# A change to a kernel

A Trainium2 kernel in raw Bass. Each change is traced through the code before it is run; then its result is given, and at the end why.

## The inputs

The reference program's inputs, by name, type and shape:

~~~text
r_user_rep: float32 [512, 512]
r_indices: int32 [512, 50]
L0_rec_item_embeddings: float32 [12500, 512]
L0_rec_W_fuse: float32 [1024, 512]
L0_rec_b_fuse: float32 [512]
L0_rec_W_proj: float32 [512, 12500]
L0_rec_b_proj: float32 [12500]
~~~

## The kernel

This version passes the check below. Parts that the changes do not touch are left out, as marked.

~~~python
from contextlib import ExitStack
import concourse.bass as bass
from concourse import mybir
P = 128
F32 = mybir.dt.float32
F32R = mybir.dt.float32r
BF16 = mybir.dt.bfloat16
I32 = mybir.dt.int32
ALU = mybir.AluOpType
ACT = mybir.ActivationFunctionType
AX_X = mybir.AxisListType.X
TILES = 4
HK = 4
CHUNK = 500
RESIDENT = 7
ROUNDS = 9
UNITS = 7
SLOTS = (11, 11, 17, 17)
LISTING = 2
LISTED = 7
SORTED = 24
RING = 9
USES = tuple(n + (t < LISTING) for t, n in enumerate(SLOTS))
START = tuple(sum(USES[:t]) for t in range(TILES))
HOME_AT = (2, 2, 2, 2)
LAPS_AT = (9, 8, 7, 7)
DVE_FIRST = 7
PE_FIRST = SLOTS[0] - DVE_FIRST
# ... lines 29 to 39 stand in the diff
    K = indices.shape[1] // TILES
    V = table.shape[0]
    CHUNKS = V // CHUNK
    LAST = V - 1
    COLUMNS = SORTED + K
    assert B == TILES * P and H == HK * P and V % CHUNK == 0 and CHUNKS == RESIDENT + 2 * ROUNDS
    assert max(SLOTS) + 2 < SORTED < K and AHEAD + 2 * (RESIDENT - 1) == SLOTS[-1] and SLOTS[0] + 2 + LISTED <= SORTED
# ... lines 47 to 49 left out
    out_dram = out.rearrange("(t p) v -> t p v", p=P)
    out_pairs = out.rearrange("(q s p) v -> s p q v", q=2, s=2, p=P)
    with ExitStack() as ctx:
        def sb(name, shape, dt=F32):
            return ctx.enter_context(nc.sbuf_tensor(name, shape, dt))
        def sem(name):
            return ctx.enter_context(nc.semaphore(name))
        w_hi = sb("w_hi", [P, 2 * UNITS, 2, CHUNK], F32R)
        w_lo = sb("w_lo", [P, 2 * UNITS, 2, CHUNK], F32R)
        w_raw = sb("w_raw", [P, 2, HK, CHUNK])
# ... lines 60 to 65 left out
        raws = [w_raw[:, 0, :, :], w_raw[:, 1, :, :]] + [
            early[:, a, :, :].rearrange("p k n -> p (k n)")[:, 0:HK * CHUNK].rearrange("p (k n) -> p k n", n=CHUNK)
            for a in range(2)]
        out_sb = sb("out_sb", [P, OUT_SLOTS, CHUNK])
        key_left = sb("key_left", [P, 2, K])
        key_sorted = sb("key_sorted", [P, SORTED])
        mask = sb("mask", [P, TILES, SORTED])
# ... lines 73 to 78 left out
        laps_i = sb("laps_i", [1, TILES], I32)
        n_left = sb("n_left", [P, TILES])
        too_many = sb("too_many", [P, LISTING])
        offset = sb("offset", [P, LISTING])
        list_row = sb("list_row", [P, LISTING], I32)
        list_sum = sb("list_sum", [P, LISTING, 3])
        token = sb("token", [P, 1])
        bf_col = sb("bf_col", [P, HK])
        ident = sb("ident", [P, P])
        with ExitStack() as first:
            def fb(name, shape, dt=F32):
                return first.enter_context(nc.sbuf_tensor(name, shape, dt))
            w0_hi = fb("w0_hi", [P, HK, CHUNK], F32R)
            w0_lo = fb("w0_lo", [P, HK, CHUNK], F32R)
            ring = fb("ring", [P, RING, H])
            home = fb("home", [P, H])
            total = fb("total", [P, H])
            last_rows = fb("last_rows", [P, H])
            wf_ret = fb("wf_ret", [P, HK, H])
            ret_t = fb("ret_t", [P, HK, P])
        with ExitStack() as lists:
            def lb(name, shape):
                return lists.enter_context(nc.sbuf_tensor(name, shape, BF16))
            spots = lb("spots", [P, LISTING, LISTED, P])
# ... lines 103 to 105 left out
            listing = lb("listing", [P, LISTING, LISTED, 4])
            spot = lb("spot", [P, LISTING, LISTED + 1])
            counts_b = lb("counts_b", [P, TILES])
            extras = lb("extras", [P, LISTING])
            ones = lb("ones", [P, 2])
        part_out = sb("part_out", [P, 2, 2, CHUNK])
        odd_sum = sb("odd_sum", [P, 2, CHUNK])
        first_bias = sb("first_bias", [P, 2, CHUNK])
# ... lines 114 to 117 left out
        t_sums = sb("t_sums", [P, 2, 2, CHUNK])
        kept_sums = [f_sum[:, :, 0:CHUNK], odd_sum[:, :, :]]
        pair_bias = [[t[:, j, 0:CHUNK] for j in range(2)] for t in (
            first_bias, s_sum[:, :, :].rearrange("p (a b) n -> p a (b n)", a=2))]
        pair_out = [part_out[:, 0, :, :], part_out[:, 1, :, :], out_sb[:, 0:2, :]]
# ... lines 123 to 128 stand in the diff
        bias_split = f_lo[:, TILES - 1, :, :].rearrange("p k n -> p (k n)")[:, 0:CHUNK]
        bias_pick = f_hi[:, TILES - 1, 0, 0:RESIDENT]
        kept = [ret_t[:, k, :] for k in range(HK)] + [out_sb[:, 2, j * P:(j + 1) * P] for j in range(2)]
        places = out_sb[:, 2, 2 * P:3 * P]
        places_i = ring[:, RING - 1, 0:P].bitcast(I32)
        fused_ps = banks[0:HK]
        total_ps = banks[4]
        wide_ps = banks[5:8]
        first_ps = wide_ps[2]
        offset_ps = wide_ps[0][:, 0:2 * LISTING]
# ... lines 139 to 144 stand in the diff
        wf_user_landed = [sem(f"wf_user_landed{k}") for k in range(HK)]
        wf_ret_landed = sem("wf_ret_landed")
        last_landed = sem("last_landed")
        bf_landed = sem("bf_landed")
        bias_rows_landed = sem("bias_rows_landed")
        bias_hi_ready = sem("bias_hi_ready")
        bias_lo_ready = sem("bias_lo_ready")
        w_landed = [[sem(f"w_landed{e}_{h}") for h in range(2)] for e in range(4)]
        bias_landed = [sem(f"bias_landed{c}") for c in range(RESIDENT)]
        out_stored = [sem(f"out_stored{s}") for s in range(OUT_SLOTS)]
        slot_landed = [sem(f"slot_landed{p}") for p in range(RING)]
# ... lines 156 to 161 left out
        packed = sem("packed")
# ... lines 163 to 169 left out
        dve_step = sem("dve_step")
# ... lines 171 to 175 left out
        n_left_ready = sem("n_left_ready")
        mask_ready = sem("mask_ready")
        kept_ready = sem("kept_ready")
        added = sem("added")
        home_added = sem("home_added")
        last_added = sem("last_added")
        slot_summed = sem("slot_summed")
        late_summed = sem("late_summed")
        user_fused = sem("user_fused")
        ret_turned = sem("ret_turned")
# ... lines 186 to 192 left out
        copied = sem("copied")
        seeded = sem("seeded")
# ... lines 195 to 214 left out
        pair_stored = [sem(f"pair_stored{s}") for s in range(OUT_SLOTS)]
        def raw_of(c):
            return c % 4
        def raw_uses(c):
            return c // 4 + 1
        def chunk_unit(of, c, k):
            if c == 0:
                return (w0_hi, w0_lo)[of][:, k:k + 2, :]
            return (w_hi, w_lo)[of][:, 2 * (c - 1) + k // 2, :, :]
        def chunk_rows(of, c, k):
            if c == 0:
                return (w0_hi, w0_lo)[of][:, k, :]
            return (w_hi, w_lo)[of][:, 2 * (c - 1) + k // 2, k % 2, :]
# ... lines 228 to 232 left out
            return raws[pair_raw(i, j)][:, 2 * k:2 * k + 2, :]
        def unit_place(i, u):
            return (2 * (RESIDENT - 1) + UNITS * (i % 2) + u) % (2 * UNITS)
        def unit(of, i, u):
# ... lines 237 to 242 stand in the diff
        def units_made(i, u):
            return UNITS * i + u + 1
        def pair_loads(i):
            return i // 2 + 1
        def static(t):
            return SLOTS[t] + 1
        def place(t, i):
            return (START[t] + i) % RING
        def slot_uses(t, i):
            return (START[t] + i) // RING + 1
        def last_add(t):
            return SLOTS[t] - 1 - PE_LAST if t == 1 else SLOTS[t] - 1
# ... lines 255 to 274 stand in the diff
                      .then_inc(w_landed[raw_of(c)][h], 16)
            def load_bias(c):
                sp.dma_start(bias[:, BIAS_AT[c]:BIAS_AT[c] + 1, 0:CHUNK],
                             bp_dram[:, c * CHUNK:(c + 1) * CHUNK].unsqueeze(1).to_broadcast([P, 1, CHUNK]))\
                  .then_inc(bias_landed[c], 16)
            def store(t, c):
                g = group_of(t, c)
                wait_copied(sp, g)
                sp.dma_start(out_dram[t, :, c * CHUNK:(c + 1) * CHUNK], out_sb[:, g % OUT_SLOTS, :])\
                  .then_inc(out_stored[g % OUT_SLOTS], 16)
            sp.dma_start(idx[:, 0:K], indices[:, 0:K]).then_inc(first_idx_landed, 16)
            for k in range(HK):
                sp.dma_start(wf_user[:, k, :], wf_dram[0, :, k, :]).then_inc(wf_user_landed[k], 16)
# ... lines 288 to 293 stand in the diff
                sp.dma_start(bias_rows[row:row + RESIDENT, :],
# ... lines 295 to 311 stand in the diff
                    load_bias(c)
            def load_block(i, k, j):
                sp.dma_start(b_block(i, k, j), w_proj[pair_chunk(i, j), :, 2 * k:2 * k + 2, :])\
# ... lines 315 to 319 left out
            def load_pair_bias(i):
                for j in range(2):
                    c = pair_chunk(i, j)
                    sp.dma_start(pair_bias[i % 2][j].unsqueeze(1),
                                 bp_dram[:, c * CHUNK:(c + 1) * CHUNK].unsqueeze(1).to_broadcast([P, 1, CHUNK]))\
                      .then_inc(pair_bias_landed[i % 2][j], 16)
            def store_pair(i, n):
# ... lines 327 to 329 left out
                sp.wait_ge(pair_evacuated, e + 1)
                sp.dma_start(out_pairs[half, :, :, c * CHUNK:(c + 1) * CHUNK], pair_out[e % OUT_SLOTS])\
                  .then_inc(pair_stored[e % OUT_SLOTS], 16)
# ... lines 333 to 338 left out
            sp.wait_ge(seeded, 2 * RESIDENT + 2)
            load_block(1, 0, 0)
            for c in range(RESIDENT):
                if c == 1:
                    sp.wait_ge(projected, group_of(TILES - 1, 0) + 1)
                    load_pair_bias(0)
                store(3, c)
                if c == 1:
                    sp.wait_ge(seeded, 2 * RESIDENT + 5)
# ... lines 348 to 350 left out
                if c == 4:
                    sp.wait_ge(seeded, 3 * RESIDENT)
                    load_block(1, 1, 1)
            sp.wait_ge(s_lo_ready, 2)
            load_pair_bias(1)
            for i in range(ROUNDS):
                if i + 2 < ROUNDS:
                    sp.wait_ge(unit_lo, units_made(i, B22))
# ... lines 359 to 367 left out
            for q in range(2):
                sp.wait_ge(last_evacuated, q + 1)
                c = CHUNKS - 1
                sp.dma_start(out_dram[2 * q, :, c * CHUNK:(c + 1) * CHUNK], pair_out[(4 * ROUNDS - 1) % OUT_SLOTS][:, q, :])\
                  .then_inc(last_stored, 16)
            for s in range(OUT_SLOTS):
                sp.wait_ge(out_stored[s], 16 * len(range(s, TILES * RESIDENT, OUT_SLOTS)))
                sp.wait_ge(pair_stored[s], 16 * len(range(s, 4 * ROUNDS - 1, OUT_SLOTS)))
            sp.wait_ge(last_stored, 32)
        @block.gpsimd
        def _(pool):
            nc.gpsimd.memset(ident[:], 0.0).then_inc(zeroed, 1)
            nc.gpsimd.memset(rows[:, :, COLUMNS:COLUMNS + 1], 0).then_inc(padded, 1)
            nc.gpsimd.memset(total[:], 0.0).then_inc(total_zeroed, 1)
# ... lines 382 to 384 left out
            nc.gpsimd.affine_select(out=ident[:], in_=ident[:], compare_op=ALU.not_equal, fill=1.0, base=0,
# ... lines 386 to 390 left out
            def place_free(t, i):
                q = START[t] + i - RING
                if q < 0:
# ... lines 394 to 402 stand in the diff
                else:
                    pool.wait_ge(added, adds_done(u, j))
            def gather_home(t):
                if t:
                    pool.wait_ge(home_added, t)
                gather(home[:], rows[:, t, 0:1]).then_inc(home_landed[t], 16)
            def more_laps(t):
# ... lines 410 to 412 left out
                laps = pool.value_load(laps_i[0:1, t:t + 1], min_val=2, max_val=COLUMNS - SLOTS[t])
                with pool.Fori(1, laps) as lap:
# ... lines 415 to 417 left out
                    gather(home[:], lap_row[:, t:t + 1], compute_op=ALU.add).then_inc(home_landed[t], 16)
            for t in range(TILES):
                for i in range(USES[t]):
                    if t == 0 and (i == 0 or (i + 1) % 8 == 0):
                        pool.wait_ge(rows_ready, (i + 1) // 8 + 1)
                    elif i == 0:
# ... lines 424 to 428 left out
                    if i == SLOTS[t]:
# ... lines 430 to 432 left out
                    gather(ring[:, place(t, i), :], list_row[:, t:t + 1] if i == SLOTS[t] else rows[:, t, i + 1:i + 2],
                           **skip).then_inc(slot_landed[place(t, i)], 16)
        @block.scalar
        def _(act):
            for k in range(HK):
                act.dma_start(user_t[:, k, :], user_dram[k]).then_inc(user_landed[k], 16)
            def split_hi(c, halves=(0, 1)):
                for h in halves:
                    act.wait_ge(w_landed[raw_of(c)][h], 16 * raw_uses(c))
                    nc.scalar.copy(chunk_unit(0, c, 2 * h), raws[raw_of(c)][:, 2 * h:2 * h + 2, :])\
                      .then_inc(hi_ready, 1)
            def keep(i):
                nc.scalar.activation(kept[i], ident[:], ACT.Copy, scale=mask[:, 0, DVE_FIRST + i + 1:DVE_FIRST + i + 2])\
                  .then_inc(kept_ready, 1)
            def mean(t):
                act.wait_ge(ret_turned, t + 1)
# ... lines 449 to 451 left out
                    nc.scalar.mul(ret_t[:, k, :], turn_bank(t)[:, k * P:(k + 1) * P], 1.0 / K).then_inc(ret_ready, 1)
            def share_last(t):
                act.wait_ge(n_left_ready, 1)
# ... lines 455 to 461 stand in the diff
                for n in parts:
                    act.wait_ge(fused, HK * t + n + 1)
                    nc.scalar.activation(f_hi[:, t, n, :], fused_ps[n][:, t * P:(t + 1) * P], ACT.Identity,
                                         bias=bf_col[:, n:n + 1]).then_inc(f_hi_ready, 1)
            def keep_last(j):
                act.wait_ge(mask_ready, 2)
                act.wait_ge(fused, HK)
                nc.scalar.activation(ret_t[:, j, :], ident[:], ACT.Copy,
                                     scale=mask[:, 1, last_add(1) + j + 2:last_add(1) + j + 3]).then_inc(kept_ready, 1)
            def copy_out(t, c):
                g = group_of(t, c)
                act.wait_ge(projected, g + 1)
                if g >= OUT_SLOTS:
# ... lines 475 to 489 stand in the diff
            act.wait_ge(ident_ready, 1)
            nc.scalar.copy(ident_b[:], ident[:]).then_inc(ident_b_ready, 1)
            act.wait_ge(mask_ready, 1)
            for i in range(PE_FIRST):
                keep(i)
            nc.scalar.copy(bias_pick, ident[:, 0:RESIDENT]).then_inc(bias_hi_ready, 1)
# ... lines 496 to 537 stand in the diff
            copy_out(1, RESIDENT - 1)
            fused_hi(2, (0, 1))
            seed(2, 1)
            fused_hi(2, (2, 3))
            seed(2, 2)
            for c in range(RESIDENT - 3):
                copy_out(2, c)
                seed(2, c + 3)
            copy_out(2, RESIDENT - 3)
# ... lines 547 to 550 left out
            def unit_hi_of(i, u):
                if u in (B11, B21):
                    act.wait_ge(pair_landed[pair_raw(i, 0)][u == B21], 16 * pair_loads(i))
                elif u == B22:
# ... lines 555 to 557 left out
                if i < 2:
                    if unit_place(i, u) < 2 * (RESIDENT - 1):
                        act.wait_ge(projected, group_of(TILES - 1, 1 + unit_place(i, u) // 2) + 1)
                elif u in (B21,):
                    act.wait_ge(c_done, i - 1)
                elif u in (T1, B22):
# ... lines 564 to 567 left out
            def keep_sum(i, n):
# ... lines 569 to 571 left out
                elif n == 2:
                    act.wait_ge(pair_evacuated, 4 * i + 1)
                elif n == 0 and i:
                    act.wait_ge(pair_evacuated, 4 * (i - 1) + 2)
                nc.scalar.copy(kept_sums[n % 2], a_ps[i % 2][:, :, 0:CHUNK]).then_inc(sum_kept, 1)
            def seed_b(i):
# ... lines 578 to 582 left out
                nc.scalar.copy(b_ps[:, :, 0:CHUNK], pair_bias[i % 2][1].unsqueeze(1).to_broadcast([P, 2, CHUNK]))\
                  .then_inc(b_seeded, 1)
            def seed_c(i):
# ... lines 586 to 590 left out
                nc.scalar.copy(c_ps[:, :, 0:CHUNK], pair_bias[i % 2][0].unsqueeze(1).to_broadcast([P, 2, CHUNK]))\
                  .then_inc(c_seeded, 1)
            unit_hi_of(0, B11)
            copy_out(2, RESIDENT - 2)
            seed(3, 0)
            mean(3)
            copy_out(2, RESIDENT - 1)
            fused_hi(3, (0, 1))
            seed(3, 1)
            fused_hi(3, (2, 3))
            seed(3, 2)
            s_hi_of(0)
            copy_out(3, 0)
            seed(3, 3)
            s_hi_of(1)
            copy_out(3, 1)
            seed(3, 4)
            unit_hi_of(0, T2)
            unit_hi_of(0, B21)
            copy_out(3, 2)
# ... lines 611 to 650 left out
        def _(dve):
# ... lines 652 to 656 left out
            def keys(a, b):
                here, raw = key[:, a:b], idx[:, a:b]
# ... lines 659 to 661 left out
            def number():
# ... lines 663 to 669 left out
                for t in range(LISTING):
                    m = nc.vector.tensor_copy(listing[:, t, :, 2], token[:].to_broadcast([P, LISTED]))
                then(m)
            def key_of(t):
                return key[:, t * K:(t + 1) * K] if t < LISTING else rows[:, t, SORTED:COLUMNS].bitcast(F32)
            def sort(t):
                src = key_of(t)
                for n in range(SORTED // 8):
                    top = key_sorted[:, 8 * n:8 * n + 8]
                    then(nc.vector.max(top, src))
                    if t == 0:
                        nc.vector.tensor_scalar(rows[:, t, 8 * n:8 * n + 8], top, -1.0, None, ALU.mult)\
# ... lines 682 to 685 left out
                if t:
                    nc.vector.tensor_scalar(rows[:, t, 0:SORTED], key_sorted[:], -1.0, None, ALU.mult)\
                      .then_inc(rows_ready, 1)
                nc.vector.tensor_scalar(mask[:, t, :], key_sorted[:], -float(LAST), None, ALU.is_gt)\
                  .then_inc(mask_ready, 1)
                nc.vector.tensor_scalar(lap_row[:, t:t + 1], key_sorted[:, static(t):static(t) + 1], -1.0, None, ALU.mult)\
                  .then_inc(lap_row_set[t], 1)
                if t < LISTING:
                    later_keys = key_sorted[:, static(t) + 1:static(t) + 1 + LISTED]
                    then(nc.vector.tensor_scalar(listing[:, t, :, 0], later_keys, -1.0, -float(LAST), ALU.mult, ALU.add))
                    then(nc.vector.scalar_tensor_tensor(listing[:, t, :, 1], later_keys, float(LAST),
                                                        listing[:, t, :, 0], ALU.add, ALU.add))
                nc.vector.tensor_scalar(rows[:, t, SORTED:COLUMNS], src, -1.0, None, ALU.mult)\
# ... lines 699 to 702 left out
            def count():
                then(nc.vector.tensor_scalar(flags, key[:], -float(LAST), None, ALU.is_gt))
                then(nc.vector.tensor_reduce(n_inner[:], flags.rearrange("p (t k) -> p t k", k=K), AX_X, ALU.add))
                nc.vector.tensor_copy(counts_b[:], n_inner[:]).then_inc(counted, 1)
                nc.vector.tensor_scalar(extras[:], n_inner[:, 0:LISTING], -float(static(0) + 1), 0.0, ALU.add, ALU.max)\
                  .then_inc(counted, 1)
                then(nc.vector.tensor_copy(rows[:, LISTING:TILES, SORTED:COLUMNS].bitcast(F32),
                                           key[:, LISTING * K:TILES * K].rearrange("p (t k) -> p t k", k=K)))
            def count_columns():
                first, rest = most[:, 0:LISTING], most[:, LISTING:TILES]
# ... lines 713 to 715 left out
                nc.vector.tensor_scalar(over[:, 0, LISTING:TILES], rest, base + 0.5, float(SORTED - base),
                                        ALU.is_gt, ALU.mult)
                then(nc.vector.tensor_scalar(over[:, 0, 0:LISTING], first, static(0) + 1 + LISTED + 0.5, None, ALU.is_gt))
                nc.vector.tensor_scalar(over[:, 1, LISTING:TILES], rest, SORTED + 0.5, float(K), ALU.is_gt, ALU.mult)
                then(nc.vector.scalar_tensor_tensor(too_many[:], offset_ps[:, LISTING:2 * LISTING], P + 0.5,
                                                    over[:, 0, 0:LISTING], ALU.is_gt, ALU.max))
                nc.vector.scalar_tensor_tensor(offset[:], too_many[:], FAR, offset_ps[:, 0:LISTING], ALU.mult, ALU.add)
                nc.vector.tensor_scalar(first, too_many[:], float(COLUMNS - static(0) - 1), float(static(0) + 1),
                                        ALU.mult, ALU.add)
                then(nc.vector.scalar_tensor_tensor(rest, over[:, 0, LISTING:TILES], float(base),
                                                    over[:, 1, LISTING:TILES], ALU.add, ALU.add))
                nc.vector.tensor_scalar(laps_i[:, 0:LISTING], most[0:1, 0:LISTING], float(SLOTS[0]), None, ALU.subtract)\
                  .then_inc(laps_ready, 1)
                nc.vector.tensor_scalar(laps_i[:, LISTING:TILES], most[0:1, LISTING:TILES], float(SLOTS[-1]), None,
                                        ALU.subtract).then_inc(laps_ready, 1)
            def count_left():
                then(nc.vector.tensor_tensor(taken[:, 1, :], n_inner[:], most[:], ALU.min))
                then(nc.vector.tensor_scalar(taken[:, 0, :], n_inner[:], 1.0, None, ALU.max))
                for a, b in ((0, LISTING), (LISTING, TILES)):
                    m = nc.vector.scalar_tensor_tensor(taken[:, 1, a:b], taken[:, 1, a:b], float(static(a)),
                                                       taken[:, 0, a:b], ALU.max, ALU.subtract)
# ... lines 737 to 744 stand in the diff
                nc.vector.tensor_tensor(spots[:, t, :, :], places_b[:].unsqueeze(1).to_broadcast([P, LISTED, P]),
# ... lines 746 to 752 stand in the diff
            def list_taken(t):
                if t:
                    dve.wait_ge(fused, HK)
                nc.vector.tensor_scalar(ret_t[:, PE_LAST, :] if t else kept[PE_FIRST], places, list_sum[:, t, 2:3],
                                        None, ALU.is_equal).then_inc(list_kept, 1)
# ... lines 758 to 766 stand in the diff
                    dve.wait_ge(home_added, t + 1)
                else:
                    dve.wait_ge(added, adds_done(t, i - 1))
                if i == last_add(t):
# ... lines 771 to 788 stand in the diff
                      .then_inc(lap_row_set[t], 1)
                dve.wait_ge(home_landed[t], laps * 16)
                nc.vector.tensor_tensor(total_ps[:] if t else total[:], total_ps[:], home[:], ALU.add).then_inc(home_added, 1)
            def split_lo(c, halves=(0, 1)):
                for h in halves:
                    dve.wait_ge(hi_ready, 2 * c + h + 1)
                    raw, hi, lo = raws[raw_of(c)], chunk_unit(0, c, 2 * h), chunk_unit(1, c, 2 * h)
                    for k in range(2):
                        m = nc.vector.tensor_tensor(lo[:, k, :], raw[:, 2 * h + k, :], hi[:, k, :].bitcast(F32),
                                                    ALU.subtract)
                    m.then_inc(lo_ready, 1)
            def bias_lo():
                dve.wait_ge(bias_hi_ready, 3)
                nc.vector.tensor_tensor(bias_split[LO_ROW:LO_ROW + RESIDENT, :], bias_rows[LO_ROW:LO_ROW + RESIDENT, :],
                                        bias_split[LO_ROW:LO_ROW + RESIDENT, :].bitcast(F32), ALU.subtract)\
                  .then_inc(bias_lo_ready, 1)
            def fused_lo(t, parts=range(HK)):
                for n in parts:
                    dve.wait_ge(f_hi_ready, HK * t + n + 1)
                    nc.vector.scalar_tensor_tensor(f_lo[:, t, n, :], fused_ps[n][:, t * P:(t + 1) * P],
                                                   bf_col[:, n:n + 1], f_hi[:, t, n, :].bitcast(F32),
                                                   ALU.add, ALU.subtract).then_inc(f_ready, 1)
            def add_pair(t, i):
                add(t, i)
                add(t, i + 1)
            def f_of(a, k):
                return f_sum[:, a, 2 * k * P:2 * (k + 1) * P]
            def f_total(q):
                dve.wait_ge(f_ready, HK * (2 * q + 2))
                if q == 0:
                    dve.wait_ge(ret_turned, TILES)
                nc.vector.tensor_tensor(f_sum[:, :, :].rearrange("p a n -> p (a n)"),
                                        f_hi[:, 2 * q:2 * q + 2, :, :].rearrange("p t k n -> p (t k n)").bitcast(F32),
                                        f_lo[:, 2 * q:2 * q + 2, :, :].rearrange("p t k n -> p (t k n)").bitcast(F32),
                                        ALU.add).then_inc(f_summed, 1)
            def s_start(q):
# ... lines 825 to 827 left out
                nc.vector.tensor_tensor(s_sum[:, 0, :], f_of(1, 0), f_of(1, 1), ALU.add).then_inc(s_step, 1)
# ... lines 829 to 841 left out
            def t_sum(i, n):
                here, there = [t_sums[:, x, :, :] for x in range(2)]
                if n == 1:
# ... lines 845 to 848 left out
                    m = nc.vector.tensor_tensor(here, b_block(i, 0, 1), b_block(i, 0, 0), ALU.subtract)
                elif n == 2:
# ... lines 851 to 854 left out
                    m = nc.vector.tensor_tensor(there, b_block(i, 1, 1), here, ALU.subtract)
                elif n == 3:
# ... lines 857 to 866 left out
            def evacuate_pair(i, n):
# ... lines 868 to 872 left out
                elif n == 1:
# ... lines 874 to 876 left out
                elif n == 2:
                    dve.wait_ge(a_done, 4 * i + 4)
                    ps, with_it = a_ps[i % 2], pair_bias[i % 2][0].unsqueeze(1).to_broadcast([P, 2, CHUNK])
# ... lines 880 to 882 left out
                if e >= OUT_SLOTS:
                    dve.wait_ge(pair_stored[e % OUT_SLOTS], 16 * (e // OUT_SLOTS))
                elif e == 2:
                    for s in range(2):
# ... lines 887 to 892 stand in the diff
            sort(0)
            dve.wait_ge(idx_landed, 16)
            keys(K, TILES * K)
            count()
            sort(1)
# ... lines 898 to 923 stand in the diff
            add(1, 2)
            add(1, 3)
            split_lo(3)
            add(1, 4)
            add(1, 5)
            split_lo(4)
            add(1, 6)
            add(1, 7)
# ... lines 932 to 947 stand in the diff
                        add(t + 1, AHEAD + 2 * c)
                        add(t + 1, AHEAD + 2 * c + 1)
                        if AHEAD + 2 * c + 1 == HOME_AFTER[t + 1]:
# ... lines 951 to 953 left out
                    elif t == 1:
# ... lines 955 to 957 left out
                if t == 1:
                    fused_lo(2)
                    add_pair(3, 2)
                    add(3, 4)
# ... lines 962 to 1016 left out
            dve.wait_ge(pair_stored[e % OUT_SLOTS], 16 * (e // OUT_SLOTS))
            for q in range(2):
                dve.wait_ge(last_done, q + 1)
                nc.vector.tensor_tensor(pair_out[e % OUT_SLOTS][:, q, :], b_ps[:, q, 0:CHUNK], kept_sums[1][:, q, :],
                                        ALU.add).then_inc(last_evacuated, 1)
        @block.tensor
        def _(pe):
# ... lines 1024 to 1029 left out
                return m
            def sum_in(rows_in, taken, first=False, last=False, ps=first_ps):
                for k in range(HK):
                    m = nc.tensor.matmul(ps[:, k * P:(k + 1) * P], rows_in[:, k * P:(k + 1) * P], taken,
# ... lines 1034 to 1040 stand in the diff
                        pe.wait_ge(kept_ready, PE_FIRST + j + 1)
                    else:
                        pe.wait_ge(list_kept, 2)
                    pe.wait_ge(slot_landed[place(1, i)], 16 * slot_uses(1, i))
                    sum_in(ring[:, place(1, i), :], ret_t[:, j, :], first=(j == 0), ps=turn_bank(1)).then_inc(late_summed, 1)
            def turn_sum(t):
                if t == 1:
                    turn_slots()
# ... lines 1049 to 1055 stand in the diff
                m.then_inc(ret_turned, 1)
            def fuse(t):
                if t == 0:
                    pe.wait_ge(wf_ret_landed, 16)
                for n in range(HK):
                    for k in range(HK):
                        if n == 0:
                            pe.wait_ge(ret_ready, HK * t + k + 1)
                        m = nc.tensor.matmul(fused_ps[n][:, t * P:(t + 1) * P], wf_ret[:, k, n * P:(n + 1) * P],
                                             ret_t[:, k, :], start=False, stop=(k == HK - 1), skip_group_check=True)
                    m.then_inc(fused, 1)
            def project(t, c, ps, first=False, halfway=None, on_bias=False):
                for k in range(HK):
# ... lines 1069 to 1072 left out
                    if first:
                        pe.wait_ge(f_ready, HK * t + k + 1)
                    hi, lo = chunk_rows(0, c, k), chunk_rows(1, c, k)
                    for f, w in ((f_hi, hi), (f_hi, lo), (f_lo, hi)):
                        m = nc.tensor.matmul(ps[:, 0:CHUNK], f[:, t, k, :], w, start=False,
                                             stop=(f is f_lo and k == HK - 1), skip_group_check=on_bias)
                m.then_inc(projected, 1)
# ... lines 1080 to 1086 stand in the diff
                    pe.wait_ge(bias_lo_ready, 1)
                    pe.wait_ge(listed, LISTING)
                if t == 0:
                    nc.tensor.matmul(group_bank(t, c)[:, 0:CHUNK],
                                     bias_pick[:, c:c + 1].to_broadcast([P, P]),
                                     bias_split, start=True, stop=False)
                project(t, c, group_bank(t, c), first=(c == 0), halfway=halfway, on_bias=(t > 0))
            def sum_slot(i):
                if i < SLOTS[0]:
                    pe.wait_ge(kept_ready, i - DVE_FIRST + 1)
# ... lines 1097 to 1109 stand in the diff
            pe.wait_ge(counted, 2)
            for t in range(TILES):
                nc.tensor.matmul(first_ps[:, t * P:(t + 1) * P], counts_b[:, t:t + 1].to_broadcast([P, P]), ident_b[:],
                                 start=True, stop=True)
            pe.wait_ge(places_ready, 2)
            nc.tensor.matmul(offset_ps[:, 0:LISTING], later[:], extras[:], start=True, stop=True)
            nc.tensor.matmul(offset_ps[:, LISTING:2 * LISTING], ones[:, 0:1].to_broadcast([P, P]), extras[:],
# ... lines 1117 to 1134 stand in the diff
                    if halfway is not None:
                        fuse(halfway)
            def block_product(i, u, ps, rows_of, start=False, stop=False, pairs=range(2)):
                pe.wait_ge(unit_lo, units_made(i, u))
                for q in pairs:
                    for k in range(2):
                        f, f_rest = rows_of(q, k)
                        hi, lo = unit(0, i, u)[:, k, :], unit(1, i, u)[:, k, :]
                        nc.tensor.matmul(ps[:, q, 0:CHUNK], f, hi, start=start and k == 0, stop=False,
                                         skip_group_check=True)
                        nc.tensor.matmul(ps[:, q, 0:CHUNK], f, lo, start=False, stop=False, skip_group_check=True)
                        m = nc.tensor.matmul(ps[:, q, 0:CHUNK], f_rest, hi, start=False, stop=stop and k == 1,
# ... lines 1147 to 1152 left out
            wait_copied(pe, group_of(TILES - 1, RESIDENT - 4))
            for i in range(ROUNDS):
# ... lines 1155 to 1157 left out
                elif i >= 2:
# ... lines 1159 to 1163 left out
                else:
                    project_resident(TILES - 1, RESIDENT - 1)
# ... lines 1166 to 1179 left out
def kernel(**inputs):
# ... lines 1181 to 1187 left out
    laid = {
# ... lines 1189 to 1194 left out
        "w_proj": w_proj.reshape(HK, P, -1, CHUNK).transpose(2, 1, 0, 3),
# ... lines 1196 to 1206 left out
~~~

## The check

Each version is built for the chip and then run in the instruction-level simulator with its race detector on. The run must end, and the outputs must be finite and agree with the reference within bounds. A version can fail by a data race, a semaphore race, a deadlock, NaN or inf, wrong values, a read of memory that it has not written, or a refusal by the build. The simulator fills memory that was never written with NaN and refuses most reads of bytes that still belong to an earlier tile. The race detector takes semaphore waits and drains, with what follows from them, as order. Queue order serves between TensorE's matmuls and transposes, except in the row-tile case below; on another engine it does not order a compute instruction's write after an earlier compute instruction's read, whatever the distance. It also counts as data races, when nothing orders them, two engines on one PSUM bank and 32-partition quadrant, reads included; two matmuls from different row tiles of one tiling mode into one bank and quadrant; and two Pool instructions in which different Q7 cores both read or both write the same 16 partitions, the cores being counted from each operand's start partition. A wait on an engine's compute instruction covers its earlier compute instructions. Most reads of SBUF or PSUM bytes last written under another tensor's name are refused, padding included.

## Change 1, to the kernel above

~~~diff
--- before.py
+++ after.py
@@ -29,11 +29,12 @@
 PE_LAST = 0
 AHEAD = 5
 TURN_EVERY = RESIDENT + 1
-HOME_AFTER = (0, 7, 6, 6)
+HOME_AFTER = (6, 7, 6, 6)
 FAR = 1024.0
 OUT_SLOTS = 3
 BIAS_AT = (4, 5, 6, 7, 0, 2, 3)
 LO_ROW = 32
+WARM = 16
 GATE = 9
 def retrieval_scores(nc, user_t_in, indices, table, w_fuse, b_fuse, last_item, w_proj, b_proj, out):
     H, B = user_t_in.shape
@@ -123,6 +124,7 @@
         pairs_ps = [ctx.enter_context(nc.psum_tensor(f"pair{i}", [P, 2, 512], F32)) for i in range(4)]
         banks = [pairs_ps[i // 2][:, i % 2, :] for i in range(8)]
         idx = out_sb[:, 0, 0:TILES * K].bitcast(I32)
+        warm = w_hi[:, 2 * UNITS - 1, :, :].rearrange("p k n -> p (k n)")
         key = out_sb[:, 0, TILES * K:2 * TILES * K]
         flags = out_sb[:, 1, 0:TILES * K]
         bias_rows = total[:, 0:CHUNK]
@@ -139,6 +141,7 @@
         list_ps = wide_ps[1][:, 0:3 * LISTING].rearrange("p (t a) -> p t a", a=3)
         b_ps, c_ps = pairs_ps[0], pairs_ps[1]
         a_ps = pairs_ps[2:4]
+        warm_ready = sem("warm_ready")
         first_idx_landed = sem("first_idx_landed")
         idx_landed = sem("idx_landed")
         user_landed = [sem(f"user_landed{k}") for k in range(HK)]
@@ -237,6 +240,7 @@
             return (w_hi, w_lo)[of][:, unit_place(i, u), :, :]
         B11, T2, B21, T3, T1, T4, B22 = range(UNITS)
         LAST_GROUP = TILES * RESIDENT - 1
+        LATE = RESIDENT - 1
         def unit_source(i, u):
             return {B11: b_block(i, 0, 0), B21: b_block(i, 1, 0), B22: b_block(i, 1, 1), T3: b_block(i, 0, 1),
                     T1: t_sums[:, 0, :, :], T2: t_sums[:, 1, :, :], T4: t_sums[:, 1, :, :]}[u]
@@ -255,20 +259,30 @@
         def adds_done(t, i):
             return (DVE_FIRST if t else 0) + sum(last_add(u) + 1 for u in range(1, t)) + i + 1
         def turn_bank(t):
+            if t == 1:
+                return wide_ps[LATE % 3]
             return wide_ps[(TURN_EVERY * t - 1) % 3] if t else first_ps
         def group_bank(t, c):
             if group_of(t, c) == LAST_GROUP:
                 return wide_ps[1]
+            if t < 2 and c == LATE:
+                return wide_ps[(TURN_EVERY + LATE - 1 + t) % 3]
+            if t == 1:
+                return wide_ps[(LATE + 1 + c) % 3]
             return wide_ps[(TURN_EVERY * t + c) % 3]
         def group_of(t, c):
+            if t < 2 and c == LATE:
+                return 2 * LATE + t
+            if t == 1:
+                return LATE + c
             return RESIDENT * t + c
         def wait_copied(engine, g):
             engine.wait_ge(copied, g + 1)
         block = ctx.enter_context(nc.Block())
         @block.sync
         def _(sp):
-            def load_chunk(c):
-                for h in range(2):
+            def load_chunk(c, halves=(0, 1)):
+                for h in halves:
                     if c >= 4:
                         sp.wait_ge(lo_ready, 2 * (c - 4) + h + 1)
                     sp.dma_start(raws[raw_of(c)][:, 2 * h:2 * h + 2, :], w_proj[c, :, 2 * h:2 * h + 2, :])\
@@ -288,6 +302,7 @@
                 if k == 0:
                     sp.dma_start(idx[:, K:TILES * K], indices[:, K:TILES * K]).then_inc(idx_landed, 16)
             sp.dma_start(last_rows[:], last_item.to_broadcast([P, H])).then_inc(last_landed, 16)
+            sp.wait_ge(slot_landed[place(0, 0)], 16)
             load_chunk(0)
             sp.wait_ge(total_zeroed, 1)
             for row in (0, LO_ROW):
@@ -295,17 +310,19 @@
                              b_proj[0:RESIDENT * CHUNK].rearrange("(c n) -> c n", n=CHUNK))\
                   .then_inc(bias_rows_landed, 16)
             sp.dma_start(bf_col[:], b_fuse).then_inc(bf_landed, 16)
-            load_chunk(1)
+            load_chunk(1, (0,))
             sp.dma_start(wf_ret[:], wf_dram[1]).then_inc(wf_ret_landed, 16)
+            load_chunk(1, (1,))
             sp.wait_ge(user_fused, 1)
             sp.wait_ge(slot_landed[place(0, GATE)], 16 * slot_uses(0, GATE))
-            for c in range(2, RESIDENT):
+            for c in range(2, LATE):
                 load_chunk(c)
-            sp.wait_ge(w_landed[raw_of(RESIDENT - 1)][1], 16 * raw_uses(RESIDENT - 1))
+            sp.wait_ge(slot_landed[place(1, 7)], 16 * slot_uses(1, 7))
             for c in range(RESIDENT):
                 if BIAS_AT[c] >= HK:
                     sp.wait_ge(lo_ready, 2 * 4)
                     load_bias(c)
+            load_chunk(LATE)
             for c in range(RESIDENT):
                 if BIAS_AT[c] < HK:
                     sp.wait_ge(lo_ready, 2 * RESIDENT)
@@ -394,9 +411,7 @@
                     return
                 u = max(u for u in range(TILES) if START[u] <= q)
                 j = q - START[u]
-                if u == 0 and j == SLOTS[0]:
-                    pool.wait_ge(ret_turned, 1)
-                elif u == 0 and j >= DVE_FIRST:
+                if u == 0 and j >= DVE_FIRST:
                     pool.wait_ge(slot_summed, j - DVE_FIRST + 1)
                 elif j > last_add(u):
                     pool.wait_ge(late_summed, j - last_add(u))
@@ -455,7 +470,7 @@
                 act.wait_ge(last_landed, 16)
                 if t == 1:
                     act.wait_ge(home_added, 1)
-                else:
+                elif t > 1:
                     act.wait_ge(added, adds_done(t - 1, last_add(t - 1)))
                 nc.scalar.activation(total_ps[:], last_rows[:], ACT.Copy, scale=n_left[:, t:t + 1]).then_inc(last_added, 1)
             def fused_hi(t, parts=range(HK)):
@@ -475,15 +490,22 @@
                     act.wait_ge(out_stored[g % OUT_SLOTS], 16 * (g // OUT_SLOTS))
                 nc.scalar.copy(out_sb[:, g % OUT_SLOTS, :], group_bank(t, c)[:, 0:CHUNK]).then_inc(copied, 1)
             def store_first(c):
-                act.wait_ge(copied, c + 1)
-                act.dma_start(out_dram[0, :, c * CHUNK:(c + 1) * CHUNK], out_sb[:, c % OUT_SLOTS, :])\
-                  .then_inc(out_stored[c % OUT_SLOTS], 16)
+                g = group_of(0, c)
+                act.wait_ge(copied, g + 1)
+                act.dma_start(out_dram[0, :, c * CHUNK:(c + 1) * CHUNK], out_sb[:, g % OUT_SLOTS, :])\
+                  .then_inc(out_stored[g % OUT_SLOTS], 16)
             def seed(t, c):
                 act.wait_ge(bias_landed[c], 16)
                 if c == 2:
                     act.wait_ge(ret_ready, HK * (t + 1))
                 elif group_of(t, c) == LAST_GROUP:
                     act.wait_ge(copied, LAST_GROUP - 1)
+                elif t == 1 and c < LATE:
+                    act.wait_ge(copied, group_of(1, c - 3) + 1 if c > 2 else group_of(0, LATE - 2 + c) + 1)
+                elif t == 1:
+                    act.wait_ge(copied, group_of(1, LATE - 2) + 1)
+                elif t == 2 and c == 0:
+                    act.wait_ge(copied, group_of(0, LATE) + 1)
                 else:
                     act.wait_ge(copied, group_of(t, c - 3) + 1 if c > 2 else group_of(t - 1, RESIDENT - 2 + c) + 1)
                 nc.scalar.copy(group_bank(t, c)[:, 0:CHUNK], bias[:, BIAS_AT[c], 0:CHUNK]).then_inc(seeded, 1)
@@ -496,42 +518,46 @@
             act.wait_ge(bias_hi_ready, 1)
             nc.scalar.copy(bias_pick[LO_ROW:LO_ROW + RESIDENT, :],
                            ident[LO_ROW:LO_ROW + RESIDENT, LO_ROW:LO_ROW + RESIDENT]).then_inc(bias_hi_ready, 1)
+            share_last(0)
             act.wait_ge(bias_rows_landed, 32)
             nc.scalar.copy(bias_split, bias_rows).then_inc(bias_hi_ready, 1)
             act.wait_ge(packed, LISTING)
             split_hi(0)
-            split_hi(1)
+            split_hi(1, (0,))
             share_last(1)
             mean(0)
-            split_hi(2, (0,))
+            split_hi(1, (1,))
             act.wait_ge(bf_landed, 16)
             fused_hi(0)
-            split_hi(2, (1,))
+            split_hi(2)
             split_hi(3)
-            for c in range(RESIDENT):
-                if c == RESIDENT - 1:
+            for c in range(LATE):
+                if c == LATE - 1:
                     share_last(2)
                     mean(1)
                 copy_out(0, c)
-                if c < PE_LAST:
-                    keep_last(c)
                 store_first(c)
                 if c == 2:
                     split_hi(5)
                 elif c in (0, 1):
                     split_hi(4, (c,))
-                elif c in (3, 4):
-                    split_hi(6, (c - 3,))
             seed(1, 0)
             fused_hi(1, (0, 1))
             seed(1, 1)
             fused_hi(1, (2, 3))
             seed(1, 2)
-            for c in range(RESIDENT - 3):
+            split_hi(LATE, (0,))
+            for c in range(LATE - 3):
                 copy_out(1, c)
                 seed(1, c + 3)
-            copy_out(1, RESIDENT - 3)
-            copy_out(1, RESIDENT - 2)
+                if c == 0:
+                    split_hi(LATE, (1,))
+            copy_out(1, LATE - 3)
+            copy_out(1, LATE - 2)
+            seed(1, LATE)
+            copy_out(1, LATE - 1)
+            copy_out(0, LATE)
+            store_first(LATE)
             seed(2, 0)
             share_last(3)
             mean(2)
@@ -737,8 +763,6 @@
                 then(m)
                 nc.vector.scalar_tensor_tensor(n_left[:], taken[:, 1, :], float(K), most[:], ALU.add, ALU.subtract)\
                   .then_inc(n_left_ready, 1)
-                dve.wait_ge(n_left_ready, 1)
-                dve.wait_ge(last_landed, 16)
             def list_spots(t):
                 then(nc.vector.scalar_tensor_tensor(spot[:, t, 0:LISTED], places[:, 0:LISTED], offset[:, t:t + 1],
                                                     mask[:, t, static(t) + 1:static(t) + 1 + LISTED], ALU.add, ALU.mult))
@@ -746,7 +770,7 @@
                                         spot[:, t, 0:LISTED].unsqueeze(2).to_broadcast([P, LISTED, P]), ALU.is_equal)\
                   .then_inc(spots_ready, 1)
             def list_rows(t):
-                dve.wait_ge(packed, t + 1)
+                dve.wait_ge(packed, LISTING)
                 then(nc.vector.tensor_copy(list_sum[:, t, :], list_ps[:, t, :]))
                 nc.vector.scalar_tensor_tensor(list_row[:, t:t + 1], list_sum[:, t, 0:1], float(LAST), list_sum[:, t, 1:2],
                                                ALU.add, ALU.subtract).then_inc(listed, 1)
@@ -758,9 +782,6 @@
             def add(t, i):
                 here = ring[:, place(t, i), :]
                 dve.wait_ge(slot_landed[place(t, i)], 16 * slot_uses(t, i))
-                if t == 0 and i == 0:
-                    nc.vector.tensor_scalar(total_ps[:], here, mask[:, 0, 1:2], None, ALU.mult).then_inc(added, 1)
-                    return
                 if i == 0:
                     dve.wait_ge(last_added, t + 1)
                 elif t and i == HOME_AFTER[t] + 1:
@@ -771,18 +792,13 @@
                     dve.wait_ge(ret_turned, t)
                 nc.vector.scalar_tensor_tensor(total[:] if i == last_add(t) else total_ps[:], here,
                                                mask[:, t, i + 1:i + 2], total_ps[:], ALU.mult, ALU.add).then_inc(added, 1)
-            def add_last():
-                dve.wait_ge(added, adds_done(0, DVE_FIRST - 1))
-                nc.vector.scalar_tensor_tensor(total_ps[:], last_rows[:], n_left[:, 0:1], total_ps[:], ALU.mult, ALU.add)\
-                  .then_inc(last_added, 1)
             def add_home(t):
                 if t == 0:
                     dve.wait_ge(padded, 1)
                 laps = dve.value_load(laps_i[0:1, t:t + 1], min_val=2, max_val=COLUMNS - SLOTS[t])
+                dve.wait_ge(added, adds_done(t, HOME_AFTER[t]))
                 if t == 0:
-                    dve.wait_ge(last_added, 1)
-                else:
-                    dve.wait_ge(added, adds_done(t, HOME_AFTER[t]))
+                    dve.wait_ge(bias_lo_ready, 1)
                 with dve.Fori(1, laps) as lap:
                     dve.wait_ge(home_landed[t], lap * 16 + 16)
                     nc.vector.tensor_copy(lap_row[:, t:t + 1], rows[:, t, bass.ds(lap + static(t), 1)])\
@@ -887,6 +903,7 @@
                         dve.wait_ge(out_stored[s], 16 * len(range(s, TILES * RESIDENT, OUT_SLOTS)))
                 nc.vector.tensor_tensor(pair_out[e % OUT_SLOTS], ps[:, :, 0:CHUNK], with_it, ALU.add)\
                   .then_inc(pair_evacuated, 1)
+            nc.vector.memset(warm[:, 0:2 * P].bitcast(F32), 1.0).then_inc(warm_ready, 1)
             number()
             dve.wait_ge(first_idx_landed, 16)
             keys(0, K)
@@ -898,26 +915,25 @@
             sort(2)
             count_columns()
             list_spots(0)
+            count_left()
+            list_spots(1)
             for i in range(4):
                 add(0, i)
             list_rows(0)
             list_taken(0)
-            list_spots(1)
             for i in range(4, DVE_FIRST):
                 add(0, i)
-            count_left()
-            add_last()
             bias_lo()
-            dve.wait_ge(bias_lo_ready, 1)
             dve.wait_ge(laps_ready, 2)
             add_home(0)
             split_lo(0)
             list_rows(1)
-            split_lo(1)
             fused_lo(0, (0,))
+            split_lo(1, (0,))
             fused_lo(0, (1,))
             add(1, 0)
             fused_lo(0, (2, 3))
+            split_lo(1, (1,))
             add(1, 1)
             list_taken(1)
             split_lo(2)
@@ -932,16 +948,16 @@
             split_lo(5, (0,))
             add_home(1)
             split_lo(5, (1,))
-            split_lo(6, (0,))
             for i in range(8, last_add(1) + 1):
                 add(1, i)
-            split_lo(6, (1,))
             add_pair(2, 0)
             add(2, 2)
             fused_lo(1, (0, 1))
             add(2, 3)
             fused_lo(1, (2, 3))
+            split_lo(LATE, (0,))
             add(2, 4)
+            split_lo(LATE, (1,))
             for t in (1, 2):
                 for c in range(RESIDENT):
                     if c < RESIDENT - 1:
@@ -1034,7 +1050,7 @@
                                          start=(first and k == 0), stop=last, skip_group_check=True)
                 return m
             def turn_slots():
-                wait_copied(pe, group_of(0, RESIDENT - 3))
+                wait_copied(pe, group_of(0, LATE - 3))
                 for j in range(PE_LAST + 1):
                     i = last_add(1) + 1 + j
                     if j < PE_LAST:
@@ -1049,7 +1065,7 @@
                     pe.wait_ge(added, adds_done(1, last_add(1)))
                     sum_in(total[:], ident[:], last=True, ps=turn_bank(1)).then_inc(ret_turned, 1)
                     return
-                wait_copied(pe, group_of(t - 1, RESIDENT - 3))
+                wait_copied(pe, group_of(t - 1, LATE - 1 if t == 2 else RESIDENT - 3))
                 pe.wait_ge(added, adds_done(t, last_add(t)))
                 for k in range(HK):
                     m = nc.tensor.transpose(turn_bank(t)[:, k * P:(k + 1) * P], total[:, k * P:(k + 1) * P], ident[:])
@@ -1080,7 +1096,7 @@
             def project_resident(t, c, halfway=None):
                 g = group_of(t, c)
                 if t:
-                    pe.wait_ge(seeded, g - RESIDENT + 1)
+                    pe.wait_ge(seeded, RESIDENT * (t - 1) + c + 1)
                 elif g >= 3:
                     wait_copied(pe, g - 3)
                 if g == 0:
@@ -1097,13 +1113,16 @@
                 else:
                     pe.wait_ge(list_kept, 1)
                 pe.wait_ge(slot_landed[place(0, i)], 16 * slot_uses(0, i))
-                return sum_in(ring[:, place(0, i), :], kept[i - DVE_FIRST], first=(i == DVE_FIRST), last=(i == SLOTS[0]))
+                return sum_in(ring[:, place(0, i), :], kept[i - DVE_FIRST], first=(i == DVE_FIRST))
             def pack_list(t):
                 pe.wait_ge(spots_ready, t + 1)
                 for j in range(LISTED):
                     m = nc.tensor.matmul(list_ps[:, t, :], spots[:, t, j, :], listing[:, t, j, 0:3],
                                          start=(j == 0), stop=(j == LISTED - 1), skip_group_check=True)
                 m.then_inc(packed, 1)
+            pe.wait_ge(warm_ready, 1)
+            for x in range(WARM):
+                nc.tensor.matmul(total_ps[:, 0:2 * P], warm[:, 0:P], warm[:, 0:2 * P], start=True, stop=True)
             user_part(0)
             pe.wait_ge(ident_ready, 1)
             pe.wait_ge(ident_b_ready, 1)
@@ -1117,18 +1136,24 @@
                              start=True, stop=True).then_inc(counts_moved, 1)
             user_part(1)
             user_part(2)
-            pack_list(0)
             user_part(3).then_inc(user_fused, 1)
-            pack_list(1)
+            for t in range(LISTING):
+                pack_list(t)
             pe.wait_ge(laps_ready, 2)
             for i in range(DVE_FIRST, USES[0]):
-                if i == SLOTS[0]:
-                    pe.wait_ge(home_added, 1)
-                    sum_in(total[:], ident[:])
-                m = sum_slot(i)
-                m.then_inc(slot_summed if i < SLOTS[0] else ret_turned, 1)
+                sum_slot(i).then_inc(slot_summed, 1)
+            pe.wait_ge(home_added, 1)
+            sum_in(total[:], ident[:], last=True).then_inc(ret_turned, 1)
             fuse(0)
-            for t in range(TILES):
+            for c in range(LATE):
+                project_resident(0, c, 1 if c == LATE - 1 else None)
+            fuse(1)
+            for c in range(LATE):
+                project_resident(1, c)
+            project_resident(0, LATE)
+            project_resident(1, LATE, 2)
+            fuse(2)
+            for t in range(2, TILES):
                 for c in range(RESIDENT - (t == TILES - 1)):
                     halfway = t + 1 if c == RESIDENT - 1 else None
                     project_resident(t, c, halfway)
~~~

### Trace

1. Hunks in order.
- `HOME_AFTER[0]` goes from 0 to 6; `WARM = 16`; `warm` views `w_hi` slot 13; new `warm_ready`; `LATE = 6`.
- `turn_bank`, `group_bank`, `group_of`: groups become (0,0..5)=0..5, (1,0..5)=6..11, (0,6)=12, (1,6)=13.
- SP: chunk 0 waits for ring slot 0; chunk 1 is split; chunk 6 moves after the first biases, behind `slot_landed[place(1, 7)]`.
- Pool `place_free`: the `ret_turned` case is dropped.
- ACT: `share_last(0)` is new; `seed` waits, `store_first` and the group order change.
- DVE: `add_last` and the special `add(0, 0)` are removed; `count_left` moves early; `list_rows` waits for `packed >= 2`; new memset of `warm`.
- PE: 16 warm matmuls into `total_ps`; the `total` sum comes last; new projection order.

2. Is the warm operand legal? `nc.vector.memset(warm[:, 0:2 * P].bitcast(F32), 1.0)` writes 256 columns under the name `w_hi`, and `pe.wait_ge(warm_ready, 1)` precedes the reads. The matmul reads them as F32R into 256 fp32 columns of bank 4, which fits one bank. Whether the build accepts an F32-view write read as float32r, the Trainium skill does not say. The other F32R tiles are written through F32R views, so this stays an open risk.

3. Is slot 13 rewritten in order? `chunk_unit` reaches at most slot 2·5+1 = 11. The first rewrite is `unit_place(0, 1)` = 13, in `unit_hi_of(0, T2)`. ACT has by then waited on `projected`, a later PE increment, and that covers the warm reads.

4. Bank 4: is `share_last(0)` ordered after the warm matmuls? It waits on `n_left_ready`, incremented in `count_left`, which follows `count_columns`. That function reads `offset_ps`, written by PE after the warm matmuls. Its opening lines 713 to 715 are left out, so the wait on `counts_moved` is not printed. The printed increment sits on a later matmul.

5. The `total_ps` chain for tile 0. `share_last(0)` gives `last_added` = 1, and `add(0, 0)` waits for `last_added >= 1`. `add(0, 1..6)` wait on `added`. Since `last_add(0)` = 10, all seven write `total_ps`. `add_home(0)` waits for `adds_done(0, 6)` = 7, which explains `HOME_AFTER[0] = 6`, and on `bias_lo_ready` before overwriting `total` (the `bias_rows` alias). `share_last(1)` waits for `home_added >= 1`. The counts of `last_added` for later tiles stay t+1. The removed DVE wait on `last_landed` is not needed, since only ACT reads `last_rows` now.

6. Is there a cycle at the start? `keep` needs `mask_ready` 1 from `sort(0)`. `count_left` comes before `add(0, 0)`, so `share_last(0)` can run. `list_rows(0)` needs `packed` 2; `list_spots(1)` is now issued before it, and `pack_list(1)` needs only that. Ring slot 0's first gather needs only `rows_ready`, so SP's new wait is met. Slot 0's second use, (0,9), needs `added >= 1`, so it is issued only after `add(0, 0)`, which itself waited for slot 0's first landing, and later waits ask 32.

7. Ring release. START = (0, 12, 24, 41). Slot (0,11), q = 11, is reused by (1,8). `place_free` now waits for `slot_summed >= 5`; the loop over i = 7..11 increments it 5 times, the fifth on the matmul that reads that slot. The count matches.

8. Banks, as indices into `wide_ps`. Groups 0..5 use 0,1,2,0,1,2. `turn_bank(1)` = 0, written halfway through group 5 after `wait_copied(pe, 3)`, group 3 being bank 0's last user. Tile 1, c = 0..5, uses (7+c)%3 = 1,2,0,1,2,0. `seed(1,0)` waits for group 4 (bank 1), `seed(1,1)` for group 5 (bank 2), `seed(1,2)` for `ret_ready >= 8` (the turn in bank 0). `seed(1,3..5)` wait for groups 6, 7, 8. Each names the previous user of its bank.

9. Late groups. Group 12 uses 13%3 = 1 and PE waits `wait_copied(pe, 9)`; group 9 is (1,3) on bank 1. Group 13 uses 14%3 = 2, and `seed(1, 6)` waits for `copied >= 11`, group 10 on bank 2. `turn_bank(2)` = 15%3 = 0 waits for group 11 on bank 0. (2,0) uses bank 1 and waits for `copied >= 13`, group 12. (2,1) uses bank 2 and waits `group_of(1, 6) + 1` = 14. `seeded` counts 1..7 for tile 1 match `RESIDENT * (t - 1) + c + 1`.

10. Do the seeded groups find their written-bits set? The Trainium skill's page "PSUM — Partial Sum Buffer" states that a start matmul clears the bank's bits and that ACT writes leave them alone. Groups 4 and 5 set columns 0:500 of banks 1 and 2; `sum_in` sets all of bank 0. Group 12's start matmul rewrites 0:500 of bank 1 before (2,0). The four transposes of turn 2 keep the old relation to (2,2). Group 13 follows group 10 with no start between.

11. Output slots. ACT copies groups in order 0..11, 12, 13, so `copied` matches g+1. `copy_out(g)` needs g//3 stores on slot g%3. Group 12 needs 3 earlier... counted: slot 0 holds 0, 3, 6, 9, so 4 stores, `16 * 4`. Group 15 needs group 12's store, issued by `store_first(LATE)`. SP's stores for tile 1 are in lines 333 to 338, left out; `store` uses `group_of`, and store(1,6) waiting for `copied >= 14` blocks nothing that groups 12 or 13 need.

12. `hi_ready` and `lo_ready` keep chunk order: (0), (1,0), (1,1), 2, 3, 4, 5, (6,0), (6,1) on both engines. `fused_lo(0, (0,))` needs `fused_hi(0)`, behind `split_hi(1, (1,))`, whose load is unconditional. `fuse(0)` needs only `mean(0)`.

13. Late biases. `BIAS_AT` < 4 covers c = 4, 5, 6, loaded after `lo_ready >= 14`. `split_lo(6, (1,))` needs `split_hi(6, (1,))`, placed after `seed(1, 3)`, whose bias (at 7) loads earlier. `seed(1, 4)` comes after it, so no cycle forms. `split_lo(6, (0,))` follows `fused_lo(1, (2, 3))`, which unblocks group 6. SP's gate on (1,7), slot 1, use 3, needs the release of (0,10), `slot_summed >= 4`. `load_chunk(6)` needs `lo_ready` 5 and 6. `add(2, 0)` needs `share_last(2)`, which needs the tile-1 adds issued before it. The early biases lose the wait on chunk 6's landing but keep `lo_ready >= 8`; the `bias` layout in lines 60 to 65 is left out.

14. `list_ps` on bank 6: PE's two packs finish before any DVE read, by `packed >= 2`. Group 1 on that bank follows `pe.wait_ge(listed, LISTING)`, and `list_rows(1)` precedes `fused_lo(0)`.

15. No printed line shows a certain fault. The open risks, in the order met, are the float32r operand of step 2 at build time, the unprinted wait of step 4 and the unprinted bias layout of step 13. The riskiest new access is group 12's start matmul into bank 6, closed by `wait_copied(pe, g - 3)`, with (2,0)'s seed closed by `group_of(0, LATE) + 1`. The forecast is that the version passes.

Verdict before the run: it passes the check (chance of passing: 62 in 100).

### Result

The version passed the check. It also gave the right result on a Trainium2 chip.

## Why change 1 passed

A near version failed with a data race:

~~~text
PsumBankConflict: PSUM bank conflict (core 0): DVE READ(pair3) and the earlier PE WRITE(pair3) both use PSUM bank 6, partitions 0-31, and nothing orders them: the earlier instruction is PE instruction #52 and engine DVE is only synchronized with PE instructions through #45.
Prior Instruction I-2233 :  PE Matmult out=[dt.float32@pair3_set+3:[[1024, 128], [1, 3]]] in=[dt.bfloat16@listing_set+52:[[56, 128], [1, 3]], dt.bfloat16@spots_set+1664:[[1792, 128], [1, 128]]] start_tensor_calc=False stop_tensor_calc=True tile_size=(128, 128) tile_position=(0, 0)  update:S[packed]++1
[cut]
~~~

From that version to this one:

~~~diff
--- before.py
+++ after.py
@@ -85,5 +85,4 @@
         list_sum = sb("list_sum", [P, LISTING, 3])
         token = sb("token", [P, 1])
-        warm = w_hi[:, 2 * UNITS - 1, :, :].rearrange("p k n -> p (k n)")
         bf_col = sb("bf_col", [P, HK])
         ident = sb("ident", [P, P])
@@ -126,4 +125,5 @@
         banks = [pairs_ps[i // 2][:, i % 2, :] for i in range(8)]
         idx = out_sb[:, 0, 0:TILES * K].bitcast(I32)
+        warm = w_hi[:, 2 * UNITS - 1, :, :].rearrange("p k n -> p (k n)")
         key = out_sb[:, 0, TILES * K:2 * TILES * K]
         flags = out_sb[:, 1, 0:TILES * K]
@@ -771,5 +771,5 @@
                   .then_inc(spots_ready, 1)
             def list_rows(t):
-                dve.wait_ge(packed, t + 1)
+                dve.wait_ge(packed, LISTING)
                 then(nc.vector.tensor_copy(list_sum[:, t, :], list_ps[:, t, :]))
                 nc.vector.scalar_tensor_tensor(list_row[:, t:t + 1], list_sum[:, t, 0:1], float(LAST), list_sum[:, t, 1:2],
~~~

The weakest place was PSUM bank 6. `list_ps = wide_ps[1][:, 0:3 * LISTING]` holds both lists in one bank: `banks[6]` is the first half of `pair3`, list 0 in columns 0 to 2, list 1 in columns 3 to 5. The change issues both packs back to back (`for t in range(LISTING): pack_list(t)`), gated by `spots_ready` alone, and moves `list_spots(1)` ahead of `list_rows(0)`.

With `dve.wait_ge(packed, t + 1)`, `list_rows(0)` was ordered only after the first pack. The message shows this: DVE is synchronized through PE #45, the write is #52, seven matmuls later (`LISTED = 7`), at `pair3_set+3`, updating `packed`: the last matmul of `pack_list(1)`. The DVE read is likely the copy of `list_ps[:, 0, :]`.

The rule stands in the message and in the Trainium skill's page "PSUM — Partial Sum Buffer": two engines on one bank and quadrant collide even at different columns, raising an error and corrupting reads. `dve.wait_ge(packed, LISTING)` puts both copies after both packs.

In the original kernel `t + 1` was safe: `list_spots(1)` followed `list_rows(0)`, and `pack_list(1)` waits for the `spots_ready` increment of `list_spots(1)`, which covers DVE's earlier copy, so the second pack started after the read.

The trace in hindsight. Step 14 decided it, "two packs finish before any DVE read, by `packed >= 2`", though the last step ranked group 12's start matmul as the riskiest access. Step 14's "`list_rows(1)` precedes `fused_lo(0)`" holds.

Step 12 is false in two details. `fuse(0)` does not need only `mean(0)`: it also has `pe.wait_ge(wf_ret_landed, 16)`. The load behind `split_hi(1, (1,))` is not unconditional: SP issues it after its new wait on `slot_landed[place(0, 0)]` and its wait on `total_zeroed`. Neither detail changes the result.

Steps 4, 11 and 13 rested on left-out lines (the wait in `count_columns`, SP's tile-1 stores, the `bias` layout); the race detector found nothing there. Step 2's doubt is settled: the build accepted the F32-view memset read as float32r, and the chip gave the right result.

To carry over. When a change lets PE write a second result into other columns of a PSUM bank while the first result is waiting to be read, check that the reader's wait counts every matmul group into that bank and quadrant that does not itself wait for the read, not just the one whose columns it reads.
